# A change to a kernel

A Trainium2 kernel in raw Bass. Each change is traced through the code before it is run; then its result is given, and at the end why.

## The inputs

From the reference program:

~~~python
kernel_name = 'mk_vit_tower_d2_tok_img1024_r4_39a4b9'
~~~

The reference program's inputs, by name, type and shape:

~~~text
x: float32 [32, 3, 96, 96]
L0_tok_W: float32 [256, 768]
L0_tok_b: float32 [256]
L0_attn_wq: float32 [256, 256]
L0_attn_wk: float32 [256, 256]
L0_attn_wv: float32 [256, 256]
L0_attn_wo: float32 [256, 256]
L0_ffn_w1: float32 [1024, 256]
L0_ffn_conv_w: float32 [1024, 1, 3]
L0_ffn_conv_b: float32 [1024]
L0_ffn_w2: float32 [256, 1024]
L1_attn_a_params: float32 [128]
L1_attn_B_w: float32 [256, 256]
L1_attn_C_w: float32 [256, 256]
L1_attn_D: float32 [256]
L1_ffn_W_exp: float32 [256, 1024]
L1_ffn_b_exp: float32 [1024]
L1_ffn_up_weights: float32 [10, 512, 2, 2]
L1_ffn_up_bias: float32 [1024]
L1_ffn_down_weights: float32 [10, 512, 2, 2]
L1_ffn_W_con: float32 [1024, 256]
L1_ffn_b_con: float32 [256]
L1_ffn_down_bias: float32 [256]
~~~

## The kernel

This version passes the check below. Parts that the changes do not touch are left out, as marked.

~~~python
from contextlib import ExitStack
import numpy as np
import concourse.bass as bass
from concourse import mybir
F32 = mybir.dt.float32
BF16 = mybir.dt.bfloat16
I32 = mybir.dt.int32
ALU = mybir.AluOpType
ACT = mybir.ActivationFunctionType
AX_X = mybir.AxisListType.X
P = 128
IMGS, SIDE, PATCH, CH = 32, 96, 16, 3
T = (SIDE // PATCH) ** 2
NTOK = IMGS * T
NT = NTOK // P
D = 256
DC = D // P
IN = PATCH * PATCH * CH
INC = IN // P
H, DK = 16, 16
HID = 1024
HC = HID // P
G = 4
GT = NTOK // G
GI = IMGS // G
# ... lines 26 to 28 left out
ROUND = 1.5 * 2.0**23
EPS = 1e-5
LOGB = 7
# ... lines 32 to 37 stand in the diff
SCALE_BATCHES = [(0, NTOK // 2 // P), (NTOK // 2 // P, 6), (6, NT)]
TILES_AFTER = {4: LN_GROUPS[2], 7: LN_GROUPS[3]}
TRIPLES = [(c, 3 * k, min(3, 8 - 3 * k)) for c in range(2) for k in range(3)]
# ... lines 41 to 44 left out
QKV_ORDER = [(0, 1, 2)] * (G - 1) + [(0, 2, 1)]
FIRST = STEP_QUADS.index(None)
# ... lines 47 to 51 left out
def vit_tower(nc, d, out):
    with ExitStack() as ctx:
        def sb(name, shape, dt=F32):
            return ctx.enter_context(nc.sbuf_tensor(name, shape, dt))
        def sem(name):
            return ctx.enter_context(nc.semaphore(name))
        wide = ctx.enter_context(nc.psum_tensor("wide", [P, 4, 512], F32))
        rows_pair = ctx.enter_context(nc.psum_tensor("rows", [P, 2, 512], F32))
        rows = [rows_pair[:, i, :] for i in range(2)]
        turn = [ctx.enter_context(nc.psum_tensor(f"turn{i}", [P, 512], F32)) for i in range(2)]
        h = sb("h", [P, NT, D])
# ... lines 63 to 75 stand in the diff
            if len(shape) == 1:
                return v
            names = "abcd"[:len(shape)]
            return v.rearrange(f"p ({' '.join(names)}) -> p {' '.join(names)}",
                               **{k: s for k, s in zip(names[1:], shape[1:])})
        x_in = view(region_x, 0, NT, INC, P)
        k2 = view(region_x, 0, DC, 2, NTOK)
        hq = region_x[:, 0:HC * NTOK // 2].bitcast(BF16).rearrange("p (m t) -> p m t", m=HC)
        down_tab = view(region_x, 0, 2032)
        con_a = view(region_x, 2032, HC, D)
        con_b = view(region_x, 2032 + 2048, HC, D)
        qT = view(region_h, 0, DC, NTOK)
        vm = view(region_h, DC * NTOK, DC, IMGS, 3 * T)
        h2 = view(region_h, 0, HC, NTOK)
        xq = region_h[:, (HC - 1) * NTOK:HC * NTOK].bitcast(BF16).rearrange("p (j d) -> p j d", j=NT)
        qk_raw = [view(region_r, 0, DC, GT), view(region_r, 576, DC, GT)]
        qk_swap = [view(region_r, 1152, DC, GT), view(region_r, 4032, DC, GT)]
        qk_cos = [view(region_r, 1728, DC, GT), view(region_r, 2304, DC, GT)]
        k_rot = view(region_r, 2880, DC, GT)
        sm = [view(region_x, DC * 2 * NTOK + H * T * i, H, T) for i in range(2)]
        pr = [view(region_x, DC * 2 * NTOK + H * T * (2 + i), H, T) for i in range(2)]
        u_flat = u[:, :, :].rearrange("p j d -> p (j d)")
        on = [view(u_flat, 256 * i, H, DK) for i in range(2)]
        ptb = [view(u_flat, 512 + 512 * i, 4, P) for i in range(2)]
        pts = [view(u_flat, 1536 + 256 * i, 2, P) for i in range(2)]
        oT = xT
        conv_a = [view(region_r, 576 * i, 2 * GT) for i in range(3)]
        conv_y = [view(region_r, 1728 + 576 * i, 2 * GT) for i in range(3)]
        conv_t = [view(region_r, 3456 + 576 * i, 2 * GT) for i in range(2)]
        ssm_t = [view(region_r, i * 2 * GT, 2, GT) for i in range(6)]
        up_z = view(region_r, 0, HC, D + 2)
        dft = view(region_e, 0, DC, D)
        dft_inv = view(region_e, 512, DC, D)
        b_in = view(region_e, 1024, DC, D)
        c_in = view(region_e, 1536, DC, D)
        up_e = view(region_e, 0, HC, D + 2)
        up_tab = view(region_e, HC * (D + 2), 2032)
        down_u = [view(region_e, 0, 1024), view(region_e, 1024, 512)]
        con_w = view(region_e, 1536, HC, D)
        w_tok = view(region_w, 0, INC, D)
        q4 = view(region_w, 0, DC, P)
        p4 = view(region_w, 256, H, 32)
        pt4 = view(region_w, 768, 4, P)
# ... lines 119 to 121 left out
        w2q = sb("w2q", [P, HC, D], BF16)
        fb = sb("fb", [P, DC, D])
        cf = sb("cf", [P, DC, D])
        w_up = sb("w_up", [P, DC, HID])
# ... lines 126 to 132 left out
        scan_mask = sb("scan_mask", [P, 2 * GT])
# ... lines 134 to 137 left out
        inv_rows = sb("inv_rows", [P, NTOK])
# ... lines 139 to 141 left out
        stat = sb("stat", [P, 2, 6])
        mv = sb("mv", [P, NT, 2])
# ... lines 144 to 150 left out
        q_sc = sb("q_sc", [P, 6, NT])
# ... lines 152 to 154 left out
        cw = sb("cw", [P, HC, 3])
        up_bias = sb("up_bias", [P, HC])
        w1_raw = w_up[:, :, :].rearrange("p c n -> p (c n)")
# ... lines 158 to 164 stand in the diff
            at[0] += n
            return consts[:, at[0] - n:at[0]]
        ident = part(P)
        cos_t, sin_t = part(T), part(T)
        k_mask, v_mask, v4_mask = part(2), part(3), part(4)
        causal, causal4 = part(T), part(32)
        ind3, ind4 = part(8), part(8)
        conv_w = vecs[:, 0:24].rearrange("p (m k) -> p m k", k=3)
        conv_b = vecs[:, 24:32]
        up_b = vecs[:, 32:40]
        x_up = vecs[:, 40:88].rearrange("p (s q r c) -> p s q r c", s=3, q=4, r=2)
        x_down = vecs[:, 88:136].rearrange("p (s q r c) -> p s q r c", s=3, q=4, r=2)
# ... lines 177 to 183 stand in the diff
            q2_ok f2_ps f2_h du_ok fb_ps fwd_g scan_ok bwd_a bwd_b spec_ok cf_ps cf_h
            up_ps up_g dn_ps dn_o
            w_sum w_tot w_clip w_ok cw_ok ssm_ps ssm_sb lam_ps lam_sb pow_ok bf_even bf_t bf_ps bf_z bf_mul bf_add bf_zz bf_tr bf_w
            dbf_u dbf_c dbf_ps dbf_w ones_ok mask_ok idb_ok du_in""".split()
        names += [f"ld_x{j}" for j in range(NT)]
        S = {n: sem(n) for n in names}
        count = {n: 0 for n in names}
        def inc(ins, name):
            count[name] += 1
            ins.then_inc(S[name], 1)
            return count[name]
        block = ctx.enter_context(nc.Block())
        def dve_program(dve):
# ... lines 197 to 205 stand in the diff
            def weight_scales():
                dve.wait_ge(S["w_tot"], 1)
                step(ts(tiny[:, 4:6], wide[:, 3, 0:2], 1.0 / (HID * D), 1e-5, ALU.mult, ALU.max))
# ... lines 209 to 211 left out
            def clip(n):
                w = (w1_raw, w2_raw)[n]
                step(ts(w, w, tiny[:, 6 + n:7 + n], 1.0, ALU.mult, ALU.min))
                inc(ts(w, w, -1.0, ROUND, ALU.max, ALU.add), "w_clip")
            def eigenvalues():
# ... lines 217 to 219 left out
                n = inc(dve.tensor_copy(om, rows[1][:, 0:1]), "lam_sb")
                dve.wait_ge(S["lam_sb"], n)
                step(tt(om2, om, om, ALU.mult))
                step(ts(den, om2, 1.0, None, ALU.add))
                step(dve.reciprocal(den, den))
                step(ts(neg2, om, -2.0, None, ALU.mult))
                step(ts(om2, om2, -1.0, 1.0, ALU.mult, ALU.add))
                dve.memset(pr_[:, 0:1], 1.0)
                dve.memset(pi_[:, 0:1], 0.0)
                tt(pr_[:, 1:2], om2, den, ALU.mult)
                step(tt(pi_[:, 1:2], neg2, den, ALU.mult))
            def double_powers(m):
# ... lines 232 to 237 left out
                stt(pr_[:, b], pr_[:, a], cm, tiny[:, 16:16 + n], ALU.mult, ALU.subtract)
                step(stt(pi_[:, b], pi_[:, a], cm, tiny[:, 32:32 + n], ALU.mult, ALU.add))
# ... lines 240 to 245 left out
            for j in range(NT):
                dve.wait_ge(S["tok_ps"], j + 1)
                n = inc(tt(h[:, j, :], tok_bank(j), bias_tok[:, :], ALU.add), "tok_h")
                dve.wait_ge(S["tok_h"], n)
                stats(j)
# ... lines 251 to 254 left out
            def softmax(n):
                dst, mask, keys = (sm4[:, :, :], causal4, 32) if n == FIRST else (sm[n % 2], causal, T)
# ... lines 257 to 259 left out
                for c in range(DC):
                    src = wide[:, :, c * 2 * keys:(c + 1) * 2 * keys].rearrange("p r (j k) -> p r j k", j=2)
# ... lines 262 to 295 left out
            def across_up(n):
                stage, k = divmod(n, HC)
                dst, src = ((up_z, up_e), (up_e, up_z), (up_z, up_e))[stage]
# ... lines 299 to 312 left out
            for g in range(G):
                cols = slice(g * GT, (g + 1) * GT)
                for a in range(2):
# ... lines 316 to 318 left out
                    dve.wait_ge(S["qk_raw"], i + 1)
                    if i >= 2:
                        dve.wait_ge(S["rope"], i - 1)
                    n = inc(dve.stream_shuffle(qk_swap[i % 2], qk_raw[i % 2], [x ^ 1 for x in range(32)]), "qk_swapped")
                    dve.wait_ge(S["qk_swapped"], n)
                    step(tt(images(qk_swap[i % 2]), images(qk_swap[i % 2]), sin_t.unsqueeze(1).broadcast_to([P, 2 * GI, T]), ALU.mult))
                    dve.wait_ge(S["qk_cos"], i + 1)
                    if a == 0:
                        inc(tt(qT[:, :, cols], qk_swap[i % 2], qk_cos[i % 2], ALU.add), "rope")
                    else:
                        if g:
                            dve.wait_ge(S["rope_k"], 2 * g)
                        n = inc(tt(k_rot, qk_swap[i % 2], qk_cos[i % 2], ALU.add), "rope")
                        dve.wait_ge(S["rope"], n)
# ... lines 333 to 337 left out
            dve.wait_ge(S["rope"], 2 * G)
# ... lines 339 to 357 left out
            def quantise(g):
                lo, hi = LN_GROUPS[g]
                dve.wait_ge(S["ln_rstd"], G + g + 1)
                for j in range(lo, hi):
                    ins = inc(ts(u[:, j, :], h[:, j, :], mv[:, j, 0:1], rstd[:, j:j + 1], ALU.subtract, ALU.mult), "lnq_x")
                dve.wait_ge(S["lnq_x"], ins)
# ... lines 364 to 379 left out
            def dequantise(n):
                half = n // HC
# ... lines 382 to 384 left out
                if n % HC == 0:
                    dve.wait_ge(S["xq_t"], HALF_TILES[half])
                if n == 0:
                    dve.wait_ge(S["bf_tr"], HC)
                inc(tt(conv_a[n % 3].rearrange("p (q t) -> p q t", q=2), wide[:, 2 * (n % 2):2 * (n % 2) + 2, 0:GT],
                       inv_rows[:, 2 * GT * half:2 * GT * (half + 1)].rearrange("p (q t) -> p q t", q=2), ALU.mult), "f1_a")
            def convolve(n):
# ... lines 392 to 394 left out
                if n in DVE_TAPS:
                    dve.wait_ge(S["f1_y0"], n + 1)
                    step(stt(y[:, :, 1:T], a[:, :, 0:T - 1], cw[:, m, 0:1], y[:, :, 1:T], ALU.mult, ALU.add))
                else:
                    dve.wait_ge(S["f1_y1"], pool_taps_before(n) + 1)
                inc(stt(y[:, :, 0:T - 1], a[:, :, 1:T], cw[:, m, 2:3], y[:, :, 0:T - 1], ALU.mult, ALU.add), "f1_y")
            def largest(batch, piece=0, pieces=1):
                lo, hi = (0, NTOK // 2) if batch == 0 else (max(NTOK // 2, SCALE_BATCHES[batch][0] * P), SCALE_BATCHES[batch][1] * P)
                lo, hi = lo + (hi - lo) * piece // pieces, lo + (hi - lo) * (piece + 1) // pieces
                dve.wait_ge(S["f1_h2"], HC if batch == 0 else 2 * HC)
                ins = dve.tensor_reduce(inv_rows[:, lo:hi], h2[:, :, lo:hi].rearrange("p m t -> p t m"), AX_X, ALU.max,
                                         apply_absolute_value=True)
                if piece == pieces - 1:
                    inc(ins, "mx_ok")
            def token_scales(batch):
                lo, hi = SCALE_BATCHES[batch]
                dve.wait_ge(S["mx_ps"], batch + 1)
                n = hi - lo
                step(dve.tensor_reduce(q_sc[:, 0, lo:hi], turn[0][:, 0:n * P].rearrange("p (j t) -> p j t", j=n), AX_X, ALU.max))
                step(ts(q_sc[:, 5, lo:hi], q_sc[:, 0, lo:hi], 1e-5, 1.0 / 127.0, ALU.max, ALU.mult))
                inc(dve.reciprocal(q_sc[:, 4, lo:hi], q_sc[:, 5, lo:hi]), "mx_sc")
                step(ts(q_sc[:, 1, lo:hi], q_sc[:, 5, lo:hi], tiny[:, 5:6], None, ALU.mult))
            def quantise_hidden(j):
                tile = slice(j * P, j * P + P)
                if j in POOL_TILES:
                    dve.wait_ge(S["q_mul"], POOL_TILES.index(j) + 1)
                else:
                    dve.wait_ge(S["ms_sb"], 1 + [lo <= j < hi for lo, hi in SCALE_BATCHES].index(True))
                    if j >= 2:
                        dve.wait_ge(S["q2_ok"], j - 1)
                    step(tt(q_tmp[j % 2], h2[:, :, tile], inv_rows[:, tile].unsqueeze(1).broadcast_to([P, HC, P]), ALU.mult))
# ... lines 426 to 432 stand in the diff
            dequantise(1)
            for n in range(2 * HC):
# ... lines 435 to 439 left out
                if HC <= n < HC + 3:
                    largest(0, n - HC, 3)
                if n == HC + 4:
# ... lines 443 to 470 stand in the diff
                if g >= 2:
                    dve.wait_ge(S["spec_ok"], g - 1)
                tt(t0.rearrange("p c (i t) -> p c i t", t=T), b.rearrange("p c (i t) -> p c i t", t=T),
                   powers[:, 0, :].unsqueeze(1).unsqueeze(1).broadcast_to([P, 2, GI, T]), ALU.mult)
                tt(ph(t1[:, 0]), ph(b[:, 1]), powered(powers_d[:, 0, :], GI), ALU.mult)
                n = inc(tt(ph(t1[:, 1]), ph(b[:, 0]), powered(powers_d[:, 1, :], GI), ALU.mult), "fwd_g")
                dve.wait_ge(S["fwd_g"], n)
                step(tt(t0, t0, t1, ALU.add))
                if g >= 2:
                    dve.wait_ge(S["bwd_b"], g - 1)
                n = inc(dve.tensor_tensor_scan(t2.rearrange("p c t -> p (c t)"), scan_mask[:, :],
                                               t0.rearrange("p c t -> p (c t)"), 0.0, ALU.mult, ALU.add), "scan_ok")
                dve.wait_ge(S["scan_ok"], n)
                inc(tt(t0.rearrange("p c (i t) -> p c i t", t=T), t2.rearrange("p c (i t) -> p c i t", t=T),
                       powers[:, 0, :].unsqueeze(1).unsqueeze(1).broadcast_to([P, 2, GI, T]), ALU.mult), "bwd_a")
            def rotate_forth(g):
# ... lines 487 to 494 stand in the diff
            def add_states(lo, hi):
# ... lines 496 to 513 stand in the diff
            dve.wait_ge(S["ld_con"], 16)
            for n, (dst, src) in enumerate(((con_b, con_a), (con_a, con_b), (con_b, con_a))):
                ins = across(LOGB + 2 - n, dst, src, lambda q, r, c: x_down[:, 2 - n, q, c, r:r + 1])
# ... lines 517 to 520 left out
            for j in range(NT):
                dve.wait_ge(S["dn_ps"], j + 1)
                dve.wait_ge(S["hb_ok"], j + 1)
                inc(tt(u[:, j, :], rows[j % 2][:, 0:D], h[:, j, :], ALU.add), "dn_o")
        block.vector(dve_program)
        @block.sync
        def _(sp):
            def load_x(*tiles):
                for j in tiles:
                    sp.dma_start(x_in[:, j], d["x"][j].rearrange("p (k t) -> p k t", k=INC)).then_inc(S[f"ld_x{j}"], 16)
            load_x(0)
            for i in range(3):
                src = d["w_tok"].rearrange("p (k n) -> p k n", k=INC)[:, 2 * i:2 * i + 2, :]
                sp.dma_start(w_tok[:, 2 * i:2 * i + 2, :], src).then_inc(S[f"ld_wtok{i}"], 16)
# ... lines 535 to 556 left out
            for s in range(LOGB):
                n = 16 << s
                q, lo = P >> s, 1 << s
                src = d[f"up{s}"].unsqueeze(1).broadcast_to([q, lo, n])
                sp.dma_start(up_tab[:, at_f:at_f + n], src).then_inc(S["ld_up"], 16)
                at_f += n
            sp.wait_ge(S["f2_ps"], NT)
            sp.dma_start(con_a, d["w_con"].rearrange("p (b n) -> p b n", b=HC)).then_inc(S["ld_con"], 16)
            at_f = 0
            for s in range(LOGB - 1, -1, -1):
                n = 16 << (LOGB - 1 - s)
                hi, q = P >> (s + 1), 2 << s
                src = d[f"down{s}"].unsqueeze(0).broadcast_to([hi, q, n])
                sp.dma_start(down_tab[:, at_f:at_f + n], src).then_inc(S["ld_down"], 16)
# ... lines 571 to 576 left out
        def _(pe):
            mm = pe.matmul
            def ln_transposes(s, wait_free):
                for j in range(NT):
                    n = max(s - 1, 0) * NT + j
                    pe.wait_ge(S["ln_x"], n + 1)
                    if n >= 2:
                        pe.wait_ge(S["ln_t"], n - 1)
                    for c in range(DC):
                        ins = pe.transpose(turn[n % 2][:, c * P:c * P + P], u[:, j, c * P:c * P + P], ident)
                    inc(ins, "ln_ps")
                    yield j
            for j in range(NT):
                pe.wait_ge(S[f"ld_x{j}"], 16)
                if j >= 4:
                    pe.wait_ge(S["tok_h"], j - 3)
# ... lines 593 to 611 left out
            pe.wait_ge(S["tok_h"], NT)
            inc(mm(rows[1][:, 0:1], sines[0:P - 1, :], tiny[0:P - 1, 0:1], start=True, stop=True), "lam_ps")
            pe.wait_ge(S["ld_consts"], 16)
            tr = ln_transposes(0, None)
            done = 0
# ... lines 617 to 621 left out
            for g in range(G):
                pe.wait_ge(S["ln_t"], done)
                for a in QKV_ORDER[g]:
# ... lines 625 to 630 left out
                    elif a < 2:
                        pe.wait_ge(S["qk_raw"], 2 * g + a - 1)
                    else:
                        pe.wait_ge(S["v_mask"], g)
                    for c in range(DC):
                        bank = wide[:, 2 * a + c, 0:GT] if a < 2 else rows[c][:, 0:GT]
# ... lines 637 to 641 left out
            def scores(n):
# ... lines 643 to 645 left out
                else:
                    pe.wait_ge(S["rope_k"], 2 * (4 * quad // GI + 1))
                if n == 0:
                    pe.wait_ge(S["qk_raw"], 2 * G)
                else:
                    pe.wait_ge(S["sc_sm"], 2 * n)
                for c in range(DC):
                    for r in range(4):
                        strip = slice(32 * r, 32 * r + 32)
                        for i in range(4):
# ... lines 656 to 660 left out
                            else:
                                t0 = (4 * quad + i) * T
# ... lines 663 to 665 left out
            def value_turn(n, c):
                pe.wait_ge(S["v_mask"], G)
# ... lines 668 to 754 left out
            for b in range(HC):
# ... lines 756 to 759 left out
                for c in range(DC):
                    ins = pe.transpose(rows[b % 2][:, c * P:c * P + P], up_z[:, b, c * P:c * P + P], ident)
# ... lines 762 to 764 left out
            def input_turn(lo, hi):
                for j in range(lo, hi):
# ... lines 767 to 772 left out
                    inc(mm(turn[j % 2][:, 256:256 + P], q_sc[:, 3, j:j + 1].broadcast_to([P, P]), ident, start=True, stop=True), "xq_ps")
            def expand(n):
                half, m = divmod(n, HC)
                pe.wait_ge(S["xq_t"], HALF_TILES[half])
# ... lines 777 to 781 left out
                for q in range(2):
                    g = 2 * half + q
                    for k in range(DC):
                        ins = mm(wide[:, 2 * (n % 2) + q, 0:GT], w1q[:, k, m * P:m * P + P], xTb[:, k, g * GT:(g + 1) * GT],
                                 start=k == 0, stop=k == DC - 1)
                inc(ins, "f1_ps")
            def magnitude_turn(batch):
                lo, hi = SCALE_BATCHES[batch]
# ... lines 790 to 794 left out
                for j in range(lo, hi):
                    ins = pe.transpose(turn[0][:, (j - lo) * P:(j - lo + 1) * P], inv_rows[:, j * P:j * P + P], ident)
                inc(ins, "mx_ps")
            def scale_rows(batch):
                lo, hi = SCALE_BATCHES[batch]
# ... lines 800 to 802 left out
                for j in range(lo, hi):
                    ins = mm(turn[1][:, (j - lo) * P:(j - lo + 1) * P], q_sc[:, 4, j:j + 1].broadcast_to([P, P]), ident,
                             start=True, stop=True)
# ... lines 806 to 817 stand in the diff
                if n in TILES_AFTER:
                    input_turn(*TILES_AFTER[n])
                expand(n)
# ... lines 821 to 824 left out
            project(0)
            project(1)
            project(2)
            magnitude_turn(1)
            project(3)
            scale_rows(1)
# ... lines 831 to 840 stand in the diff
                nonlocal done
                while done < TILES_OF_GROUP[g]:
                    next(tr)
# ... lines 844 to 869 stand in the diff
                    pe.wait_ge(S["dbf_c"], 1)
                    pe.wait_ge(S["cf_h"], NT)
# ... lines 872 to 904 stand in the diff
                    ins = mm(rows[j % 2][:, 0:D], h2[:, m, j * P:j * P + P], con_w[:, m, :], start=m == 0, stop=m == HC - 1)
                inc(ins, "dn_ps")
        @block.scalar
# ... lines 908 to 914 stand in the diff
                    n = max(s - 1, 0) * NT + j
                    act.wait_ge(S["ln_ps"], n + 1)
                    inc(act.activation(xT[:, :, j * P:j * P + P], turn[n % 2][:, 0:D].rearrange("p (c t) -> p c t", c=DC), ACT.Copy), "ln_t")
                    yield j
            def ternary(n):
                w, wq = ((w1_raw, w1q[:, :, :]), (w2_raw, w2q[:, :, :]))[n]
                act.wait_ge(S["w_clip"], n + 1)
                inc(act.activation(wq.rearrange("p a b -> p (a b)"), w, ACT.Identity, bias=neg_round[:, :]), "w_ok")
            act.wait_ge(S["pool"], 4)
            act.activation(warm[:, :], warm[:, :], ACT.Exp)
            for g in range(G - 1):
                normalise(0, g)
            for c in range(DC):
                act.wait_ge(S["ssm_ps"], 2 * (c + 1))
                inc(act.activation(fb[:, c, :], wide[:, c, 0:D], ACT.Copy), "ssm_sb")
            for c in range(DC):
                act.wait_ge(S["ssm_ps"], 4 + 2 * (c + 1))
                inc(act.activation(cf[:, c, :], wide[:, 2 + c, 0:D], ACT.Copy), "ssm_sb")
            normalise(0, G - 1)
            tr = ln_evacuate(0)
            done = n = 0
            while done < TILES_OF_GROUP[0]:
                next(tr)
                done += 1
            for g in range(G):
                for a in QKV_ORDER[g]:
                    while a == 2 and g + 1 < G and done < TILES_OF_GROUP[g + 1]:
                        next(tr)
                        done += 1
                    act.wait_ge(S["qkv_ps"], n + 1)
                    if a < 2:
                        i = 2 * g + a
                        if i >= 2:
                            act.wait_ge(S["qk_cos"], i - 1)
                            act.wait_ge(S["qk_swapped"], i - 1)
                        inc(act.activation(qk_raw[i % 2], wide[:, 2 * a:2 * a + 2, 0:GT], ACT.Copy), "qk_raw")
                        if g == 0 and a == 0:
                            ternary(0)
                    else:
                        v4 = rows_pair[:, :, 0:GT].rearrange("p c (i t) -> p c i t", t=T)
# ... lines 955 to 992 left out
            def out_evacuate(n):
                act.wait_ge(S["ot_ps"], n + 1)
                quad = STEP_QUADS[n]
                if quad is None:
                    dst = oT[:, :, :].rearrange("p c (i t) -> p c i t", t=T)[:, :, :, 0:Q0]
                else:
                    dst = oT[:, :, 4 * quad * T:4 * (quad + 1) * T].rearrange("p c (i t) -> p c i t", t=T)[:, :, :, Q0:T]
# ... lines 1000 to 1017 left out
            for b in range(HC):
                act.wait_ge(S["bf_tr"], b + 1)
                inc(act.activation(w_up[:, :, b * P:b * P + P], rows[b % 2][:, 0:D].rearrange("p (c t) -> p c t", c=DC), ACT.Copy), "bf_w")
            def taps(n):
# ... lines 1022 to 1026 left out
                ins = act.activation(conv_y[n % 3], conv_a[n % 3], ACT.Identity, bias=conv_b[:, m:m + 1], scale=cw[:, m, 1:2])
# ... lines 1028 to 1033 left out
            def silu(n):
                half, m = divmod(n, HC)
                act.wait_ge(S["f1_y"], n + 1)
                inc(act.activation(h2[:, m, 2 * GT * half:2 * GT * (half + 1)], conv_y[n % 3], ACT.Silu), "f1_h2")
            def input_evacuate(lo, hi):
                for j in range(lo, hi):
# ... lines 1040 to 1044 left out
            def scale_evacuate(batch):
                lo, hi = SCALE_BATCHES[batch]
                act.wait_ge(S["ms_ps"], batch + 1)
                inc(act.activation(inv_rows[:, lo * P:hi * P], turn[1][:, 0:(hi - lo) * P], ACT.Copy), "ms_sb")
            input_evacuate(0, HALF_TILES[0])
# ... lines 1050 to 1056 left out
                silu(n)
                if n == HC + 5:
                    scale_evacuate(0)
# ... lines 1060 to 1093 stand in the diff
        def _(pool):
            inc(pool.memset(ones[:, :], 1.0), "ones_ok")
            inc(pool.memset(half_neg[:, :], -0.5), "pool")
# ... lines 1097 to 1105 left out
                return pool.tensor_copy(v[:, :, :, 16], ind.unsqueeze(1).broadcast_to([P, 8, 8]))
            inc(indicators(vbd[0], ind3), "vbd_ones")
            inc(indicators(vbd[1], ind3), "vbd_ones")
# ... lines 1109 to 1116 stand in the diff
                    ins = pool.tensor_tensor(rstd[:, lo:hi], rs[:, 0, lo:hi], half_neg[:, lo:hi], ALU.pow)
                    if s != 1:
                        n = inc(ins, "pool")
                        pool.wait_ge(S["pool"], n)
                        ins = pool.tensor_tensor(shift[:, lo:hi], rs[:, 1, lo:hi], rstd[:, lo:hi], ALU.mult)
                    inc(ins, "ln_rstd")
            deviations(0)
            for i in range(2 * G):
                pool.wait_ge(S["qk_raw"], i + 1)
                if i >= 2:
                    pool.wait_ge(S["rope"], i - 1)
                inc(pool.tensor_tensor(qk_cos[i % 2].rearrange("p c (i t) -> p (c i) t", t=T),
                                       qk_raw[i % 2].rearrange("p c (i t) -> p (c i) t", t=T),
                                       cos_t.unsqueeze(1).broadcast_to([P, 2 * GI, T]), ALU.mult), "qk_cos")
# ... lines 1131 to 1133 left out
            pool.wait_ge(S["rope"], 2 * G)
            pool.wait_ge(S["rope_k"], 2 * G)
# ... lines 1136 to 1138 left out
            for stage, (dst, src) in enumerate(((up_z, up_e), (up_e, up_z), (up_z, up_e))):
                if stage:
                    pool.wait_ge(S["bf_add"], HC * stage)
                for q, (a, b) in enumerate(pair_blocks(LOGB + stage)):
                    for r, o in enumerate((a, b)):
                        inc(pool.tensor_tensor(dst[:, o, :], src[:, b, :], x_up[:, stage, q, r, 1:2].broadcast_to([P, D + 2]), ALU.mult), "bf_mul")
            pool.wait_ge(S["ld_rows"], 48)
            inc(pool.tensor_tensor(con_bias[:, 0, :], con_bias[:, 0, :], con_bias[:, 1, :], ALU.add), "pool")
            deviations(1)
            for n in range(2 * HC):
                if n in DVE_TAPS:
                    continue
# ... lines 1151 to 1178 stand in the diff
def chunked(w):
    k, n = w.shape
    return np.ascontiguousarray(w.reshape(k // P, P, n).transpose(1, 0, 2).reshape(P, -1))
# ... lines 1182 to 1214 left out
def lay_out(i):
    a = {k: np.asarray(v) for k, v in i.items()}
    n = SIDE // PATCH
    x = a["x"].reshape(IMGS, CH, n, PATCH, n, PATCH).transpose(0, 2, 4, 3, 5, 1).reshape(NT, P, INC, P)
    consts, dft, inverse, sines = shape_constants()
    out = {
        "x": x.transpose(0, 3, 2, 1).reshape(NT, P, INC * P),
# ... lines 1222 to 1262 left out
~~~

## The check

Each version is built for the chip and then run in the instruction-level simulator with its race detector on. The run must end, and the outputs must be finite and agree with the reference within bounds. A version can fail by a data race, a semaphore race, a deadlock, NaN or inf, wrong values, a read of memory that it has not written, or a refusal by the build. The simulator fills memory that was never written with NaN and refuses most reads of bytes that still belong to an earlier tile.

## Change 1, to the kernel above

~~~diff
--- before.py
+++ after.py
@@ -32,6 +32,8 @@
 TILES_OF_GROUP = [-(-GT * (g + 1) // P) for g in range(G)]
 LN_GROUPS = [(0 if g == 0 else TILES_OF_GROUP[g - 1], TILES_OF_GROUP[g]) for g in range(G)]
 HALF_TILES = [TILES_OF_GROUP[1], NT]
+UP_PARTS = [(0, NTOK // 2 // P * P), (NTOK // 2 // P * P, NTOK)]
+UP_GROUPS = [(0, 4), (4, 6), (6, NT)]
 STATE_TILES = [(GT * g // P, GT * (g + 1) // P) for g in range(G)]
 DVE_TAPS = (1, 3, 5, 7)
 POOL_TILES = [5, 7]
@@ -63,13 +65,24 @@
         u = sb("u", [P, NT, D])
         xT = sb("xT", [P, DC, NTOK])
         xTb = xT[:, 0, :].bitcast(BF16).rearrange("p (c t) -> p c t", c=DC)
+        def projection_bank(j):
+            return rows[j % 2 if j < 5 else 0][:, 0:D]
+        def frequency_banks(g):
+            return wide[:, 2:4, 0:GT] if g else wide[:, 0:2, 0:GT]
+        def up_banks(n):
+            if n < HC:
+                return [wide[:, n % 2, 0:UP_PARTS[0][1]]]
+            size = (UP_PARTS[1][1] - UP_PARTS[1][0]) // 2
+            return [wide[:, 2 * (n % 2) + q, 0:size] for q in range(2)]
+        def state_bank(j):
+            return rows[j % 2 if j >= 4 else 1][:, 0:D]
         def tok_bank(j):
             return (*rows, *turn)[j % 4][:, 0:D]
         region_x = sb("region_x", [P, NT * INC * P])
         region_h = sb("region_h", [P, HC * NTOK])
         region_r = sb("region_r", [P, 4608])
         region_e = sb("region_e", [P, 4096])
-        region_w = sb("region_w", [P, INC * D])
+        region_w = sb("region_w", [P, HC * P + NTOK])
         def view(region, start, *shape):
             n = int(np.prod(shape))
             v = region[:, start:start + n]
@@ -158,7 +171,7 @@
         w2_raw = view(region_e, 2048, 2048)
         w_qkv_flat = w_qkv[:, :, :, :].rearrange("p a k n -> p (a k n)")
         q_tmp = [view(region_w, 0, HC, P), view(w_qkv_flat, 0, HC, P)]
-        spec = [region_w[:, 0:NTOK], w_qkv_flat[:, 0:NTOK]]
+        spec = [region_r[:, 6 * 2 * GT:6 * 2 * GT + NTOK], view(region_w, HC * P, NTOK)]
         up_t = [inv_rows[:, 0:1024], sm4[:, :, :].rearrange("p h k -> p (h k)")]
         at = [0]
         def part(n):
@@ -177,7 +190,7 @@
         names = """ld_wtok0 ld_wtok1 ld_wtok2 ld_consts ld_vecs ld_bias ld_qkv ld_w1 ld_w2 ld_ssm ld_wo ld_rows ld_up
             ld_down ld_con st_out
             dve act pool
-            tok_ps tok_h ln_mv ln_rstd qk_swapped rope hb_ok ln_x lnq_x ln_ps ln_t qkv_ps qk_raw qk_cos rope_q rope_k v_mask
+            tok_ps tok_h ln_mv up_mv ln_rstd qk_swapped rope hb_ok ln_x lnq_x ln_ps ln_t qkv_ps qk_raw qk_cos rope_q rope_k v_mask
             sc_ps sc_sm sm_max sm_sub sm_exp vt_ps vt_sb pt_ps pt_sb o_ps o_on ot_ps ot_sb
             q4_ok vbd_ones
             wo_ps wo_h xq_ok xq_ps xq_t f1_ps f1_a f1_y0 f1_y1 f1_y f1_h2 mx_ok mx_ps mx_sc ms_ps ms_sb q_mul
@@ -197,9 +210,9 @@
             tt, ts, stt = dve.tensor_tensor, dve.tensor_scalar, dve.scalar_tensor_tensor
             def step(ins):
                 dve.wait_ge(S["dve"], inc(ins, "dve"))
-            def stats(j):
+            def stats(j, name="ln_mv"):
                 step(dve.bn_stats(stat[:, j % 2, :], h[:, j, :]))
-                inc(dve.bn_aggr(mv[:, j, :], stat[:, j % 2, :]), "ln_mv")
+                inc(dve.bn_aggr(mv[:, j, :], stat[:, j % 2, :]), name)
             def magnitudes(n):
                 dve.wait_ge(S[("ld_w1", "ld_w2")[n]], 16)
                 inc(dve.tensor_reduce(tiny[:, 2 + n:3 + n], (w1_raw, w2_raw)[n], AX_X, ALU.add, apply_absolute_value=True), "w_sum")
@@ -426,7 +439,7 @@
                 inc(ts(hq[:, :, tile], q_tmp[j % 2], ROUND, ROUND, ALU.add, ALU.subtract), "q2_ok")
             def add_projection(j):
                 dve.wait_ge(S["f2_ps"], j + 1)
-                n = inc(stt(h[:, j, :], rows[j % 2][:, 0:D], q_sc[:, 1, j:j + 1], h[:, j, :], ALU.mult, ALU.add), "f2_h")
+                n = inc(stt(h[:, j, :], projection_bank(j), q_sc[:, 1, j:j + 1], h[:, j, :], ALU.mult, ALU.add), "f2_h")
                 dve.wait_ge(S["f2_h"], n)
                 stats(j)
             dequantise(0)
@@ -443,28 +456,13 @@
                     token_scales(0)
                 if n >= HC + 6:
                     quantise_hidden(n - HC - 6)
-            quantise_hidden(2)
-            largest(1)
-            quantise_hidden(3)
-            add_projection(0)
-            add_projection(1)
-            largest(2)
-            add_projection(2)
-            add_projection(3)
-            token_scales(1)
-            quantise_hidden(4)
-            token_scales(2)
-            for j in range(5, NT):
-                quantise_hidden(j)
-                add_projection(j - 1)
-            add_projection(NT - 1)
             def powered(ap, table):
                 return ap.unsqueeze(1).broadcast_to([P, table, T])
             def ph(ap):
                 return ap.rearrange("p (i t) -> p i t", t=T)
             def rotate_back(g):
                 t0, t1, t2 = ssm_t[3 * (g % 2):3 * (g % 2) + 3]
-                b = wide[:, 2 * (g % 2):2 * (g % 2) + 2, 0:GT]
+                b = frequency_banks(g)
                 dve.wait_ge(S["fb_ps"], g + 1)
                 if g == 0:
                     dve.wait_ge(S["f1_h2"], 2 * HC)
@@ -487,8 +485,6 @@
                 t0, t1, t2 = ssm_t[3 * (g % 2):3 * (g % 2) + 3]
                 dve.wait_ge(S["bwd_a"], g + 1)
                 dve.wait_ge(S["bwd_b"], g + 1)
-                if g == 0:
-                    dve.wait_ge(S["q2_ok"], NT)
                 for c in range(2):
                     ins = tt(spec[c][:, g * GT:(g + 1) * GT], t0[:, c], t1[:, c], ALU.add)
                 inc(ins, "spec_ok")
@@ -496,18 +492,40 @@
                 for j in range(lo, hi):
                     dve.wait_ge(S["cf_ps"], j + 1)
                     dve.wait_ge(S["du_ok"], j + 1)
-                    n = inc(tt(h[:, j, :], rows[j % 2][:, 0:D], h[:, j, :], ALU.add), "cf_h")
+                    n = inc(tt(h[:, j, :], state_bank(j), h[:, j, :], ALU.add), "cf_h")
                     dve.wait_ge(S["cf_h"], n)
-                    stats(j)
+                    stats(j, "up_mv")
+            quantise_hidden(2)
+            largest(1)
+            quantise_hidden(3)
+            add_projection(0)
+            add_projection(1)
+            largest(2)
+            add_projection(2)
+            add_projection(3)
+            token_scales(1)
+            quantise_hidden(4)
+            token_scales(2)
+            quantise_hidden(5)
+            add_projection(4)
+            quantise_hidden(6)
+            add_projection(5)
             rotate_back(0)
             rotate_back(1)
-            for g in range(G):
-                rotate_forth(g)
-                if g + 2 < G:
-                    rotate_back(g + 2)
-                if g:
-                    add_states(*STATE_TILES[g - 1])
-            add_states(*STATE_TILES[G - 1])
+            rotate_forth(0)
+            quantise_hidden(7)
+            add_projection(6)
+            rotate_forth(1)
+            quantise_hidden(8)
+            add_projection(7)
+            add_states(0, 2)
+            add_projection(8)
+            add_states(2, 4)
+            rotate_back(2)
+            rotate_back(3)
+            rotate_forth(2)
+            rotate_forth(3)
+            add_states(4, NT)
             dve.wait_ge(S["ld_down"], 16 * LOGB)
             dve.wait_ge(S["bf_tr"], HC)
             inc(paths(down_u, down_tab, False), "dbf_u")
@@ -806,12 +824,14 @@
                 inc(ins, "ms_ps")
             def project(j):
                 pe.wait_ge(S["q2_ok"], j + 1)
-                if j >= 2:
+                if j >= 5:
+                    pe.wait_ge(S["f2_h"], j)
+                elif j >= 2:
                     pe.wait_ge(S["f2_h"], j - 1)
                 if j == 0:
                     pe.wait_ge(S["bf_w"], HC)
                 for m in range(HC):
-                    ins = mm(rows[j % 2][:, 0:D], hq[:, m, j * P:j * P + P], w2q[:, m, :], start=m == 0, stop=m == HC - 1)
+                    ins = mm(projection_bank(j), hq[:, m, j * P:j * P + P], w2q[:, m, :], start=m == 0, stop=m == HC - 1)
                 inc(ins, "f2_ps")
             input_turn(0, HALF_TILES[0])
             for n in range(2 * HC):
@@ -831,10 +851,8 @@
             magnitude_turn(2)
             project(4)
             scale_rows(2)
-            for j in range(5, NT):
-                project(j)
+            project(5)
             pe.wait_ge(S["ms_sb"], len(SCALE_BATCHES))
-            pe.wait_ge(S["f2_h"], NT)
             tr = ln_transposes(2, None)
             done = 0
             def freq(g):
@@ -844,26 +862,36 @@
                     done += 1
                 pe.wait_ge(S["ln_t"], NT + done)
                 if g >= 2:
-                    pe.wait_ge(S["fwd_g"], g - 1)
+                    pe.wait_ge(S["fwd_g"], g)
                 for c in range(2):
                     for k in range(DC):
-                        ins = mm(wide[:, 2 * (g % 2) + c, 0:GT], fb[:, k, c * P:c * P + P], xT[:, k, g * GT:(g + 1) * GT],
+                        ins = mm(frequency_banks(g)[:, c, :], fb[:, k, c * P:c * P + P], xT[:, k, g * GT:(g + 1) * GT],
                                  start=k == 0, stop=k == DC - 1)
                 inc(ins, "fb_ps")
             def states(lo, hi):
                 for j in range(lo, hi):
                     pe.wait_ge(S["spec_ok"], -(-P * (j + 1) // GT))
-                    if j >= 2:
-                        pe.wait_ge(S["cf_h"], j - 1)
+                    if j < 4:
+                        pe.wait_ge(S["f2_h"], 4)
+                        if j:
+                            pe.wait_ge(S["cf_h"], j)
+                    else:
+                        pe.wait_ge(S["f2_h"], NT)
+                        pe.wait_ge(S["cf_h"], max(4, j - 1))
                     for c in range(2):
-                        ins = mm(rows[j % 2][:, 0:D], spec[c][:, j * P:j * P + P], cf[:, c, :], start=c == 0, stop=c == 1)
+                        ins = mm(state_bank(j), spec[c][:, j * P:j * P + P], cf[:, c, :], start=c == 0, stop=c == 1)
                     inc(ins, "cf_ps")
             freq(0)
+            project(6)
             freq(1)
-            for g in range(2, G):
-                freq(g)
-                states(*STATE_TILES[g - 2])
-            states(*STATE_TILES[2])
+            project(7)
+            states(0, 2)
+            project(8)
+            states(2, 4)
+            freq(2)
+            while done < NT:
+                next(tr)
+                done += 1
             def butterfly_down(b):
                 if b == 0:
                     pe.wait_ge(S["dbf_u"], 1)
@@ -872,33 +900,44 @@
                 if b >= 2:
                     pe.wait_ge(S["dbf_w"], b - 1)
                 inc(mm(rows[b % 2][:, 0:D], down_u[0][:, b * P:b * P + P], con_b[:, b, :], start=True, stop=True), "dbf_ps")
-            tr = ln_transposes(3, None)
-            done = 0
-            for half in range(2):
-                while done < HALF_TILES[half]:
-                    next(tr)
-                    done += 1
-                pe.wait_ge(S["ln_t"], 2 * NT + done)
+            up_turns = ln_transposes(3, None)
+            turned = 0
+            for part, (t0, t1) in enumerate(UP_PARTS):
+                while turned < t1 // P:
+                    next(up_turns)
+                    turned += 1
+                pe.wait_ge(S["ln_t"], 2 * NT + turned)
                 for m in range(HC):
-                    n = half * HC + m
-                    if n >= 2:
+                    n = part * HC + m
+                    if n < 2:
+                        pe.wait_ge(S["fwd_g"], 1)
+                    elif part == 0:
                         pe.wait_ge(S["up_g"], n - 1)
+                    elif m == 0:
+                        pe.wait_ge(S["up_g"], HC)
+                    elif m == 1:
+                        pe.wait_ge(S["fwd_g"], G)
                     else:
-                        pe.wait_ge(S["fwd_g"], G)
-                    for q in range(2):
-                        g = 2 * half + q
+                        pe.wait_ge(S["up_g"], n - 1)
+                    banks = up_banks(n)
+                    size = (t1 - t0) // len(banks)
+                    for q, bank in enumerate(banks):
                         for k in range(DC):
-                            ins = mm(wide[:, 2 * (n % 2) + q, 0:GT], w_up[:, k, m * P:m * P + P], xT[:, k, g * GT:(g + 1) * GT],
+                            ins = mm(bank, w_up[:, k, m * P:m * P + P], xT[:, k, t0 + q * size:t0 + (q + 1) * size],
                                      start=k == 0, stop=k == DC - 1)
                     inc(ins, "up_ps")
-                    if half == 0 and m < 3:
-                        states(STATE_TILES[3][0] + m, STATE_TILES[3][0] + m + 1)
-                    if half == 1 and m >= 4:
+                    if n == 1:
+                        freq(3)
+                    if n == 5:
+                        states(4, 6)
+                    if n == 7:
+                        states(6, NT)
+                    if part == 1 and m >= 4:
                         butterfly_down(2 * (m - 4))
                         butterfly_down(2 * (m - 4) + 1)
             pe.wait_ge(S["dbf_w"], HC)
             for j in range(NT):
-                pe.wait_ge(S["up_g"], HC if (j + 1) * P <= 2 * GT else 2 * HC)
+                pe.wait_ge(S["up_g"], HC if j < UP_PARTS[0][1] // P else 2 * HC)
                 if j >= 2:
                     pe.wait_ge(S["dn_o"], j - 1)
                 for m in range(HC):
@@ -908,7 +947,7 @@
         def _(act):
             def normalise(s, g):
                 act.wait_ge(S["ln_rstd"], s * G + g + 1)
-                for j in range(*LN_GROUPS[g]):
+                for j in range(*(UP_GROUPS if s == 3 else LN_GROUPS)[g]):
                     inc(act.activation(u[:, j, :], h[:, j, :], ACT.Identity, bias=shift[:, j:j + 1], scale=rstd[:, j:j + 1]), "ln_x")
             def ln_evacuate(s):
                 for j in range(NT):
@@ -1060,34 +1099,35 @@
             scale_evacuate(1)
             scale_evacuate(2)
             tr = ln_evacuate(2)
+            normalise(2, 0)
             for g in range(G):
-                normalise(2, g)
-                if g:
-                    for _ in range(*LN_GROUPS[g - 1]):
-                        next(tr)
-            for _ in range(*LN_GROUPS[G - 1]):
-                next(tr)
+                if g == 0:
+                    normalise(2, 1)
+                elif g > 1:
+                    normalise(2, g)
+                for _ in range(*LN_GROUPS[g]):
+                    next(tr)
             tr = ln_evacuate(3)
             normalise(3, 0)
-            normalise(3, 1)
             done = 0
-            for half in range(2):
-                while done < HALF_TILES[half]:
-                    if done == 0:
-                        act.wait_ge(S["fb_ps"], G)
+            for part, (t0, t1) in enumerate(UP_PARTS):
+                while done < t1 // P:
                     next(tr)
                     done += 1
                 for m in range(HC):
-                    n = half * HC + m
+                    n = part * HC + m
                     act.wait_ge(S["up_ps"], n + 1)
-                    if n == 0:
-                        act.wait_ge(S["f2_ps"], NT)
                     act.wait_ge(S["bf_zz"], 1)
-                    inc(act.activation(h2[:, m, 2 * GT * half:2 * GT * (half + 1)].rearrange("p (q t) -> p q t", q=2),
-                                       wide[:, 2 * (n % 2):2 * (n % 2) + 2, 0:GT], ACT.Gelu, bias=up_bias[:, m:m + 1]), "up_g")
-                    if half == 0 and m in (4, 5):
-                        normalise(3, m - 2)
-                    for b in range(2 * (m - 4), 2 * (m - 4) + 2) if half == 1 and m >= 4 else ():
+                    if part == 0:
+                        dst, src = h2[:, m, t0:t1], up_banks(n)[0]
+                    else:
+                        size = (t1 - t0) // 2
+                        dst = h2[:, m, t0:t1].rearrange("p (q t) -> p q t", q=2)
+                        src = wide[:, 2 * (n % 2):2 * (n % 2) + 2, 0:size]
+                    inc(act.activation(dst, src, ACT.Gelu, bias=up_bias[:, m:m + 1]), "up_g")
+                    if n in (6, 7):
+                        normalise(3, n - 5)
+                    for b in range(2 * (m - 4), 2 * (m - 4) + 2) if part == 1 and m >= 4 else ():
                         act.wait_ge(S["dbf_ps"], b + 1)
                         inc(act.activation(con_w[:, b, :], rows[b % 2][:, 0:D], ACT.Copy), "dbf_w")
         @block.gpsimd
@@ -1109,8 +1149,11 @@
             inc(indicators(vbd4, ind4), "vbd_ones")
             def deviations(s, groups=range(G)):
                 for g in groups:
-                    lo, hi = LN_GROUPS[g]
-                    pool.wait_ge(S["ln_mv"], s * NT + hi)
+                    lo, hi = (UP_GROUPS if s == 3 else LN_GROUPS)[g]
+                    if s == 3:
+                        pool.wait_ge(S["up_mv"], hi)
+                    else:
+                        pool.wait_ge(S["ln_mv"], s * NT + hi)
                     pool.tensor_scalar(rs[:, 1, lo:hi], mv[:, lo:hi, 0], -1.0, None, ALU.mult)
                     n = inc(pool.tensor_scalar(rs[:, 0, lo:hi], mv[:, lo:hi, 1], EPS, None, ALU.add), "pool")
                     pool.wait_ge(S["pool"], n)
@@ -1151,28 +1194,39 @@
                 y = conv_y[n % 3].rearrange("p (i t) -> p i t", t=T)[:, :, 1:T]
                 pool.wait_ge(S["f1_y0"], n + 1)
                 inc(pool.tensor_tensor(y, y, conv_t[pool_taps_before(n) % 2].rearrange("p (i t) -> p i t", t=T)[:, :, 0:T - 1], ALU.add), "f1_y1")
-            for j in POOL_TILES:
+            def scale_hidden(j):
                 tile = slice(j * P, j * P + P)
                 pool.wait_ge(S["ms_sb"], 1 + [lo <= j < hi for lo, hi in SCALE_BATCHES].index(True))
                 pool.wait_ge(S["q2_ok"], j - 1)
                 inc(pool.tensor_tensor(q_tmp[j % 2], h2[:, :, tile], inv_rows[:, tile].unsqueeze(1).broadcast_to([P, HC, P]),
                                        ALU.mult), "q_mul")
-                if j == POOL_TILES[0]:
-                    deviations(2, [0])
-            deviations(2, range(1, G))
             def ph(ap):
                 return ap.rearrange("p (i t) -> p i t", t=T)
-            for g in range(G):
-                for j in range(*LN_GROUPS[g]):
+            def skip_term(lo, hi):
+                for j in range(lo, hi):
                     pool.wait_ge(S["ln_x"], NT + j + 1)
                     n = inc(pool.tensor_tensor(skip[:, j % 2, :], u[:, j, :], d_row[:, :], ALU.mult), "du_in")
                     pool.wait_ge(S["du_in"], n)
                     inc(pool.tensor_tensor(h[:, j, :], h[:, j, :], skip[:, j % 2, :], ALU.add), "du_ok")
+            def rotate_forth(g):
                 t0, t1, t2 = ssm_t[3 * (g % 2):3 * (g % 2) + 3]
                 pool.wait_ge(S["scan_ok"], g + 1)
                 pool.tensor_tensor(ph(t1[:, 0]), ph(t2[:, 1]), powers_d[:, 1, :].unsqueeze(1).broadcast_to([P, GI, T]), ALU.mult)
                 inc(pool.tensor_tensor(ph(t1[:, 1]), ph(t2[:, 0]), powers_d[:, 0, :].unsqueeze(1).broadcast_to([P, GI, T]), ALU.mult), "bwd_b")
-            deviations(3)
+            scale_hidden(POOL_TILES[0])
+            deviations(2, [0, 1])
+            scale_hidden(POOL_TILES[1])
+            rotate_forth(0)
+            skip_term(0, 2)
+            rotate_forth(1)
+            skip_term(2, 5)
+            deviations(2, [2, 3])
+            deviations(3, [0])
+            skip_term(5, 7)
+            rotate_forth(2)
+            skip_term(7, NT)
+            rotate_forth(3)
+            deviations(3, [1, 2])
             for j in range(NT):
                 pool.wait_ge(S["ln_x"], 2 * NT + j + 1)
                 inc(pool.tensor_tensor(h[:, j, :], h[:, j, :], con_bias[:, 0, :], ALU.add), "hb_ok")
~~~

### Trace

**1. The hunks in order.** With T=36: NTOK=1152, NT=9, GT=288, TILES_OF_GROUP=[3,5,7,9], STATE_TILES=(0,2),(2,4),(4,6),(6,9).
- Constants: UP_PARTS=(0,512),(512,1152); UP_GROUPS=(0,4),(4,6),(6,9).
- Bank helpers over `wide` and `rows`; `region_w` goes from 1536 to 2176 words.
- `spec` moves to `region_r[3456:4608]` and `region_w[1024:2176]`.
- Semaphore `up_mv`; `stats` takes a name.
- DVE: projections 6 to 8 are interleaved with the rotations; the `q2_ok` NT wait goes.
- PE: `project` waits, `freq`, `states` and the up loop are reordered; `f2_h` NT moves.
- ACT: `normalise`/evacuation order changes; the `fb_ps` G and `f2_ps` NT waits go.
- Pool: `scale_hidden`, `skip_term`, `rotate_forth`, `deviations` are interleaved.

**2. New `spec` bytes.** `ssm_t` fills 6·576=3456 words, so spec[0] is 3456..4608, exactly the end of region_r. It covers `conv_t`. `rotate_back(0)` waits `f1_h2` ≥ 16 before any `rotate_forth` on the same queue, and every `f1_h2` follows the convolution that consumed conv_t. spec[1] begins where `q_tmp[0]` (0..1024) ends, and `q_tmp[1]` in w_qkv is no longer shared. That is what the removed `q2_ok` NT wait protected, so its removal is covered. Lines 119 to 121 are left out. Growth is 2560 bytes per partition; the total cannot be formed.

**3. `rows` banks.** Projections 5 to 8 use rows[0], states 0 to 3 use rows[1]. project(5) waits `f2_h` 5, project(6) 6, project(8) 8: each is the previous reader of rows[0]. Project 4 is also on rows[0], and `f2_h` 5 covers it. states(0) waits `f2_h` 4, the reader of project 3, the last tile in rows[1]. states(1..3) wait `cf_h` j. states(4) on rows[0] waits `f2_h` 9; states(5) on rows[1] waits `cf_h` 4; states(6) waits `cf_h` 5; states(8) waits 7. The two rows are separate 2 KiB banks, so PE writing one while DVE reads the other does not collide.

**4. `wide` banks.** freq(0) uses banks 0,1; freq 1, 2, 3 use 2,3. freq(2) waits `fwd_g` 2 and freq(3) waits 3, so each waits for the previous reader. Up n=0 and n=1 take banks 0 and 1 after `fwd_g` 1; n=2 waits `up_g` 1, n=7 waits 6. n=8 takes banks 0,1 after `up_g` 8. n=9 takes 2,3 after `fwd_g` 4, the read of freq(3). n=10 waits 9 and n=11 waits 10. Columns are 512 or 320, within one bank.

**5. Does xT survive without ACT's `fb_ps` wait?** Evacuating stage 3 tiles 0 to 3 overwrites columns 0..512, while freq(3), issued after n=1, still reads 864..1152. freq(0) and freq(1) read 0..576, and precede the stage 3 transposes on PE. The Trainium skill's TensorE page says MATMULs start and complete in program order, so `ln_ps` 19 implies those reads ended. Tiles 4 to 8 are transposed only in part 1, after freq(2) and freq(3). No overlap remains.

**6. h2 and hq without ACT's `f2_ps` wait.** Gelu n=0 waits `up_ps` 1, and PE passed project(8)'s `q2_ok` 9 before it. All quantising reads of h2 have ended. hq is overwritten only by the sync DMA after `f2_ps` NT.

**7. mv, rstd, shift, u.** add_states(0) rewrites mv[0] only after `du_ok` 1, and Pool reaches that after `deviations(2, [0, 1])`. mv[5..8] are rewritten after `du_ok` 6 and later, behind `deviations(2, [2, 3])`. `deviations(3, [0])` rewrites rstd[0:4] after skip_term(2,5) waited `ln_x` 14, so normalise(2) has read tiles 0 to 4. Tiles 4 to 8 are rewritten after `ln_x` 18. normalise(3,0) overwrites u[0:4], whose Pool reads were awaited through `du_in` before that deviation. Counts: `ln_rstd` reaches 13, 14, 15, matching `s * G + g + 1`.

**8. `stat` slot.** The order is now add_projection(8), then add_states(2), both slot 0. Could bn_stats overwrite stat while bn_aggr still reads it? Between them add_states issues its own `tt` and waits `cf_h`; VectorE is a strict FIFO, so that later completion puts the aggregate behind.

**9. Separate counts.** Two stages interleave: ap(7), states 0 and 1, ap(8). On one semaphore `ln_mv` 27 would be ambiguous. `up_mv` separates them: dev(2) waits 21, 23, 25, 27 on ln_mv; dev(3) waits 4, 6, 9 on up_mv.

**10. Deadlock, first half.** Pool's scale_hidden(5) needs `q2_ok` 4; dev(2,[0,1]) needs ap(4), which DVE reaches after quantise 5. scale_hidden(7) needs `q2_ok` 6, given by quantise 5. ACT normalises groups 0 and 1 and evacuates five tiles; freq(0), project(6) (`q2_ok` 7, `f2_h` 6) and freq(1) run. DVE rotate_back 0 and 1 proceed; Pool rotate_forth(0) gives `bwd_b` 1. Quantise 7 has `q_mul` 2. project(7) precedes states(0,2), which precedes project(8), as DVE has ap(7), add_states(0,2), ap(8).

**11. Deadlock, second half.** Pool passes skip_term(2,5) with `ln_x` 14, then dev(2,[2,3]) after ap(8). ACT normalises (2,2) and (2,3), and freq(2) runs. dev(3,[0]) needs add_states(3), which DVE performs before rotate_back(2). normalise(3,0) lets PE turn four tiles, then n=0, n=1, freq(3), serving rotate_back(3). Pool's skip_term(5,7) precedes its rotate_forth(2), giving `spec_ok` 3 for states(4,6), issued after n=5. ACT's normalise(3,1), after gelu 6, needs `up_mv` 6, which those states give. PE n=7 needs only `up_g` 6. states(6,9) need `spec_ok` 4 after skip_term(7,9), then `up_mv` 9 frees normalise(3,2). No cycle.

**12. Rotation buffers.** rotate_back(2) writes set 0 after `spec_ok` 1 and t2 after `bwd_b` 1; rotate_back(3) waits 2 and 2. Moving both ahead of rotate_forth(2) uses two different sets.

**13. Tail.** PE's final loop takes `up_g` 8 for j<4, matching 512 columns, else 16. butterfly_down(0) keeps `cf_h` NT, so rows are free.

**14. Weighing.** No fault is found. The riskiest new access is the stage 3 evacuation into xT while freq(3) is pending; it is closed by the column split and by `freq(3)` preceding the turn of tile 4. The space total remains unseen. The forecast is a pass.

Verdict before the run: it passes the check (chance of passing: 85 in 100).

### Result

The version passed the check.

## Why change 1 passed

A near version failed with a data race:

~~~text
RaceCondition: Single-core race (core 0)
WRITE(mv) without proper synchronization with prior op READ(mv) which is Pool instruction #118, but this WRITE is only synchronized with Pool instructions through #107.
Prior Instruction I-3415 :  PL TensorScalarPtr wait:S[ln_mv]>=27 out=[dt.float32@rs_set+16:[[36, 128], [1, 2]]] in=[dt.float32@mv_set+14:[[18, 128], [2, 2]], -1] op0=AluOpType.mult reverse0=False op1=AluOpType.bypass reverse1=False apply_transpose=False is_tensor_scalar_addr=False is_scalar_tensor_tensor=False is_tensor_tensor_scan=False negate_second_output=False 
[cut]
~~~

From that version to this one (the hunks that bear on the fault; one other is left out):

~~~diff
--- before.py
+++ after.py
@@ -191,5 +191,5 @@
             ld_down ld_con st_out
             dve act pool
-            tok_ps tok_h ln_mv ln_rstd qk_swapped rope hb_ok ln_x lnq_x ln_ps ln_t qkv_ps qk_raw qk_cos rope_q rope_k v_mask
+            tok_ps tok_h ln_mv up_mv ln_rstd qk_swapped rope hb_ok ln_x lnq_x ln_ps ln_t qkv_ps qk_raw qk_cos rope_q rope_k v_mask
             sc_ps sc_sm sm_max sm_sub sm_exp vt_ps vt_sb pt_ps pt_sb o_ps o_on ot_ps ot_sb
             q4_ok vbd_ones
@@ -211,7 +211,7 @@
             def step(ins):
                 dve.wait_ge(S["dve"], inc(ins, "dve"))
-            def stats(j):
+            def stats(j, name="ln_mv"):
                 step(dve.bn_stats(stat[:, j % 2, :], h[:, j, :]))
-                inc(dve.bn_aggr(mv[:, j, :], stat[:, j % 2, :]), "ln_mv")
+                inc(dve.bn_aggr(mv[:, j, :], stat[:, j % 2, :]), name)
             def magnitudes(n):
                 dve.wait_ge(S[("ld_w1", "ld_w2")[n]], 16)
@@ -495,5 +495,5 @@
                     n = inc(tt(h[:, j, :], state_bank(j), h[:, j, :], ALU.add), "cf_h")
                     dve.wait_ge(S["cf_h"], n)
-                    stats(j)
+                    stats(j, "up_mv")
             quantise_hidden(2)
             largest(1)
@@ -1151,5 +1151,8 @@
                 for g in groups:
                     lo, hi = (UP_GROUPS if s == 3 else LN_GROUPS)[g]
-                    pool.wait_ge(S["ln_mv"], s * NT + hi)
+                    if s == 3:
+                        pool.wait_ge(S["up_mv"], hi)
+                    else:
+                        pool.wait_ge(S["ln_mv"], s * NT + hi)
                     pool.tensor_scalar(rs[:, 1, lo:hi], mv[:, lo:hi, 0], -1.0, None, ALU.mult)
                     n = inc(pool.tensor_scalar(rs[:, 0, lo:hi], mv[:, lo:hi, 1], EPS, None, ALU.add), "pool")
~~~

The weakest place is `mv` on DVE, where two LayerNorm stages now interleave: `add_projection(7)`, `add_states(0, 2)`, `add_projection(8)`. What keeps it right is `stats(j, "up_mv")` in `add_states`, with `pool.wait_ge(S["up_mv"], hi)` for stage 3. `ln_mv` then counts projections only: 18 before them, 26 after tile 7, 27 only after tile 8.

In the near version both kinds of statistics incremented `ln_mv`. State 0 alone raised 26 to 27, so Pool's wait for group (7, 9) could pass before `add_projection(8)` had written `mv[8]`. The message shows that Pool read: `wait:S[ln_mv]>=27`, `mv_set+14`, two elements two apart, which are the means of tiles 7 and 8. The writer is cut off; it is likely the `bn_aggr` of `add_projection(8)`, ordered only after Pool instruction #107 while the read is #118. Nothing then separated the read from the write.

The deciding rule follows from the code's counts and the message: a threshold on a shared counter orders a reader after a given write only if no other increment can supply that count first. With `up_mv`, 27 can come only from tile 8. Stage 3 rewrites of `mv` come after `du_ok`, behind Pool's stage 2 reads.

On a chip. No chip run of this version is shown, and a pass in the simulator leaves that open.

The trace in hindsight. The forecast was right. Step 9 decided it: "ln_mv 27 would be ambiguous" is the near version's fault, and the counts 21, 23, 25, 27 and 4, 6, 9 recount correctly.

Step 6 is false in "hq is overwritten only by the sync DMA". `con_b` starts at word 4080 and `hq` ends at 4608, so DVE's first `across` into `con_b` writes there too; it is behind `ld_con`, which follows `f2_ps` NT.

Step 11 says "No cycle" without testing `freq(3)`'s own `next(tr)` loop. It closes: the loop `while done < NT` leaves `done` at 9, so `freq(3)` turns nothing.

Step 14 ranks `xT` riskiest; the near run points to `mv`. Its open space doubt is settled: the build accepted the version. Step 2's `region_w` views gave no race.

To carry over. When a reordering interleaves two stages that increment one semaphore, recount each threshold in the new issue order and check that the other stage cannot supply the last increment. Give each stage its own counter in that count, as `ln_mv` and `up_mv` have here.
